# A change to a kernel

A Trainium2 kernel in Tile. Each change is traced through the code before it is run; then its result is given, and at the end why.

## The inputs

From the reference program:

~~~python
kernel_name = 'mk_sandwich_d1_jaxref_r4_83e46d'
_drawn_inputs = setup_inputs
def setup_inputs(seed: int=0):
    np.random.seed(seed)
    _w = jnp.asarray
    def _L0_attn_setup():
        import jax, jax.numpy as jnp
        import numpy as np
        D_MODEL = 256
        NUM_HEADS = 16
        HEAD_DIM = D_MODEL // NUM_HEADS
        key = jax.random.key(seed)
        ks = jax.random.split(key, 5)
        B, S = (1, 1024)
        scale = 0.02
        return {'x': jax.random.normal(ks[0], (B, S, D_MODEL), dtype=jnp.float32), 'w_q': jax.random.normal(ks[1], (D_MODEL, D_MODEL), dtype=jnp.float32) * scale, 'w_k': jax.random.normal(ks[2], (D_MODEL, D_MODEL), dtype=jnp.float32) * scale, 'w_v': jax.random.normal(ks[3], (D_MODEL, D_MODEL), dtype=jnp.float32) * scale, 'w_o': jax.random.normal(ks[4], (D_MODEL, D_MODEL), dtype=jnp.float32) * scale}
    _L0_attn_in = _L0_attn_setup()
    def _L0_ffn_setup():
        import jax, jax.numpy as jnp
        import numpy as np
        DIM = 256
        def _reference_tuple_inner(x, W_r, W_k, W_v, mu_r, mu_k):
            B, T, C = x.shape
            x_prev = jnp.concatenate([jnp.zeros((B, 1, C), x.dtype), x[:, :-1, :]], axis=1)
            xr = mu_r * x + (1.0 - mu_r) * x_prev
            xk = mu_k * x + (1.0 - mu_k) * x_prev
            r = jax.nn.sigmoid(jnp.einsum('btc,dc->btd', xr, W_r))
            k = jnp.einsum('btc,dc->btd', xk, W_k)
            k_act = jnp.square(jax.nn.relu(k))
            out = r * jnp.einsum('btc,dc->btd', k_act, W_v)
            new_state = x[:, -1, :]
            return (out, new_state)
        key = jax.random.key(seed)
        ks = jax.random.split(key, 6)
        B, T, C = (8, 512, DIM)
        x = jax.random.normal(ks[0], (B, T, C), dtype=jnp.float32)
        s = 1.0 / np.sqrt(C)
        W_r = jax.random.uniform(ks[1], (C, C), jnp.float32, -s, s)
        W_k = jax.random.uniform(ks[2], (C, C), jnp.float32, -s, s)
        W_v = jax.random.uniform(ks[3], (C, C), jnp.float32, -s, s)
        mu_r = jax.random.uniform(ks[4], (C,), jnp.float32)
        mu_k = jax.random.uniform(ks[5], (C,), jnp.float32)
        return {'x': x, 'W_r': W_r, 'W_k': W_k, 'W_v': W_v, 'mu_r': mu_r, 'mu_k': mu_k}
    _L0_ffn_in = _L0_ffn_setup()
    _d = {'L0_attn_x': _L0_attn_in['x'], 'L0_attn_w_q': _L0_attn_in['w_q'], 'L0_attn_w_k': _L0_attn_in['w_k'], 'L0_attn_w_v': _L0_attn_in['w_v'], 'L0_attn_w_o': _L0_attn_in['w_o'], 'L0_ffn_W_r': _L0_ffn_in['W_r'], 'L0_ffn_W_k': _L0_ffn_in['W_k'], 'L0_ffn_W_v': _L0_ffn_in['W_v'], 'L0_ffn_mu_r': _L0_ffn_in['mu_r'], 'L0_ffn_mu_k': _L0_ffn_in['mu_k']}
    _x0 = _d['L0_attn_x']
    _d['L0_attn_x'] = jax.random.normal(jax.random.fold_in(jax.random.key(seed), 1), (8, 1024, 256), dtype=_x0.dtype)
    del _x0
    return _d
def setup_inputs(seed=0):
    import zlib
    import numpy as np
    out = dict(_drawn_inputs(seed))
    spreads = {}
    factors = {}
    for name, (base, spread) in spreads.items():
        noise = np.random.default_rng([zlib.crc32(name.encode()), seed]).standard_normal(out[name].shape)
        drawn = base * np.exp(spread * noise) if base else spread * noise
        out[name] = jnp.asarray(drawn.astype(out[name].dtype))
    for name, factor in factors.items():
        out[name] = (out[name] * factor).astype(out[name].dtype)
    return out
~~~

## The kernel

This version passes the check below.

~~~python
from collections import deque
from contextlib import ExitStack
import concourse.bass as bass
import concourse.tile as tile
from concourse import mybir
from concourse.masks import make_block_diagonal, make_identity
from concourse._compat import with_exitstack
F32 = mybir.dt.float32
F32R = mybir.dt.float32r
BF16 = mybir.dt.bfloat16
I32 = mybir.dt.int32
AF = mybir.ActivationFunctionType
ALU = mybir.AluOpType
AX = mybir.AxisListType
PSUM = bass.MemoryType.PSUM
DRAM = bass.MemoryType.DRAM
PE = mybir.EngineType.PE
EPS = 1e-5
BOUND_FREE = 30.0
BOUND_LIMIT = 49.0
TINY = 1e-37
QPIECE = (0, 0, 1, 0, 2, 1)
KPIECE = (0, 1, 0, 2, 0, 1)
WQ, WK, WV, WO, WR, WKF, WVF = range(7)
@with_exitstack
def tile_sandwich(
    ctx: ExitStack,
    tc: tile.TileContext,
    x: bass.AP,
    wT: bass.AP,
    mu: bass.AP,
    out: bass.AP,
):
    nc = tc.nc
    B, T, D = x.shape
    P = 128
    H, HD = 16, 16
    NKT = T // P
    NQH = T // 512
    NC = 2
    HC = H // NC
    CORE = H * HD // NC
    cpool = ctx.enter_context(tc.tile_pool(name="cpool", bufs=1))
    dpool = ctx.enter_context(tc.tile_pool(name="dpool", bufs=2, space=DRAM))
    xp = ctx.enter_context(tc.tile_pool(name="xp", bufs=1))
    t4 = ctx.enter_context(tc.tile_pool(name="t4", bufs=6))
    t2 = ctx.enter_context(tc.tile_pool(name="t2", bufs=2))
    pp = ctx.enter_context(tc.tile_pool(name="pp", bufs=5))
    sm = ctx.enter_context(tc.tile_pool(name="sm", bufs=4))
    ps_s = ctx.enter_context(tc.tile_pool(name="ps_s", bufs=3, space=PSUM))
    ps_u = ctx.enter_context(tc.tile_pool(name="ps_u", bufs=1, space=PSUM))
    ps_d = ctx.enter_context(tc.tile_pool(name="ps_d", bufs=1, space=PSUM))
    ident = cpool.tile([P, P], F32, name="ident")
    make_identity(nc, ident)
    bdiag = cpool.tile([P, P], F32, name="bdiag")
    make_block_diagonal(nc, bdiag, HD)
    npow = cpool.tile([P, 4], F32, name="npow")
    nc.gpsimd.memset(npow, -0.5)
    ppow = cpool.tile([P, 8], F32, name="ppow")
    nc.gpsimd.memset(ppow, 0.5)
    mu_sb = cpool.tile([P, 2, 2], F32, name="mu_sb")
    nc.sync.dma_start(mu_sb, mu)
    QS = [cpool.tile([97, HC, 512], BF16, name=f"qs{i}") for i in range(3)]
    KS = [cpool.tile([97, HC, T], BF16, name=f"ks{c}") for c in range(NC)]
    V = [cpool.tile([P, NKT, H, 32], F32, name=f"v{i}") for i in range(2)]
    for qs in QS:
        nc.gpsimd.memset(qs[96:97], 1.0)
    wh = cpool.tile([P, 7, 2, D], F32R, name="wh")
    wl = cpool.tile([P, 7, 2, D], F32R, name="wl")
    flag = cpool.tile([P, 1], I32, name="flag")
    def dense_ps(name):
        return ps_d.tile([P, 512], F32, tag="d", name=name)
    def rows(t, b, lo, n):
        return t[bass.ds(b, 1), lo : lo + n, :].rearrange(
            "o (t p) d -> p (o t) d", p=P
        )
    def load_x(b, half, name):
        t = xp.tile([P, 4, D], F32, tag="x", name=name)
        nc.sync.dma_start(
            t, rows(x, b, half * 512, 512)
        )
        return t
    def row_stats(src, n, eps, name):
        st = sm.tile([P, n, 6], F32, tag="st", name=f"st_{name}")
        mv = sm.tile([P, n, 2], F32, tag="mv", name=f"mv_{name}")
        for i in range(n):
            nc.vector.bn_stats(st[:, i, :], src(i))
        for i in range(n):
            nc.vector.bn_aggr(mv[:, i, :], st[:, i, :])
        ve = sm.tile([P, n, 1], F32, tag="ve", name=f"ve_{name}")
        nc.vector.tensor_scalar(ve, mv[:, :, 1:2], eps, None, op0=ALU.add)
        rs = sm.tile([P, n, 1], F32, tag="rs", name=f"rs_{name}")
        nc.gpsimd.tensor_tensor(
            rs, ve, npow[:, 0:n].rearrange("p (n o) -> p n o", o=1), op=ALU.pow
        )
        return mv, rs
    def normalise(dst, src, mv, rs, i):
        nc.vector.tensor_scalar(
            dst, src, mv[:, i, 0:1], rs[:, i, 0:1], op0=ALU.subtract, op1=ALU.mult
        )
    def mm3(ps, ah, al, bh, bl):
        prods = [(ah, bh), (ah, bl), (al, bh)]
        n = 0
        for a, b_ in prods:
            for cc in range(2):
                nc.tensor.matmul(ps, a(cc), b_(cc), start=(n == 0), stop=(n == 5))
                n += 1
    def pre_half(b, half, dst, vt, nm):
        st = {}
        def load():
            xt = load_x(b, half, f"x_{nm}")
            mv, rs = row_stats(lambda i: xt[:, i, :], 4, EPS, f"a{nm}")
            for i in range(4):
                normalise(xt[:, i, :], xt[:, i, :], mv, rs, i)
            st["x"] = xt
        def transp(cc):
            if cc == 0:
                load()
                st["h"] = t4.tile([P, 2, 512], F32R, tag="t4", name=f"n1h_{nm}")
                st["l"] = t4.tile([P, 2, 512], F32R, tag="t4", name=f"n1l_{nm}")
            ps = dense_ps(f"tp_{nm}_{cc}")
            for i in range(4):
                nc.tensor.transpose(
                    ps[:, i * P : i * P + P], st["x"][:, i, cc * P : cc * P + P], ident
                )
            nc.scalar.copy(st["h"][:, cc, :], ps)
            nc.vector.tensor_sub(st["l"][:, cc, :], ps, st["h"][:, cc, :].bitcast(F32))
        def qk(which, c):
            w = WQ if which == 0 else WK
            ps = dense_ps(f"qk_{nm}_{which}{c}")
            sl = slice(c * P, c * P + P)
            mm3(
                ps,
                lambda cc: wh[:, w, cc, sl],
                lambda cc: wl[:, w, cc, sl],
                lambda cc: st["h"][:, cc, :],
                lambda cc: st["l"][:, cc, :],
            )
            pc = t2.tile([P, 3, 512], BF16, tag="pc", name=f"pc_{nm}_{which}{c}")
            nc.scalar.copy(pc[:, 0, :], ps)
            r = t2.tile([P, 512], F32, tag="r", name=f"r_{nm}_{which}{c}")
            nc.vector.tensor_sub(r, ps, pc[:, 0, :])
            nc.vector.tensor_copy(pc[:, 1, :], r)
            nc.gpsimd.tensor_sub(pc[:, 2, :], r, pc[:, 1, :])
            nc.sync.dma_start(dst[which][c][:, :, half * 512 : half * 512 + 512], pc)
        def vv(pr):
            ps = dense_ps(f"v_{nm}_{pr}")
            for i in range(2):
                tt = 2 * pr + i
                sl = slice(tt * P, tt * P + P)
                mm3(
                    ps[:, i * D : i * D + D],
                    lambda cc: st["h"][:, cc, sl],
                    lambda cc: st["l"][:, cc, sl],
                    lambda cc: wh[:, WV, cc, :],
                    lambda cc: wl[:, WV, cc, :],
                )
            kt = half * 4 + 2 * pr
            nc.vector.tensor_copy(
                vt[:, kt : kt + 2, :, 0:HD].rearrange("p k h d -> p (k h) d"),
                ps.rearrange("p (n d) -> p n d", d=HD),
            )
        jobs = [lambda cc=cc: transp(cc) for cc in range(2)]
        for c in range(NC):
            jobs += [lambda c=c: qk(1, c), lambda c=c: qk(0, c)]
        jobs += [lambda pr=pr: vv(pr) for pr in range(2)]
        return jobs
    def load_k(dst, c, halves=(slice(0, 1024),)):
        for sl in halves:
            for j in range(6):
                nc.sync.dma_start(
                    KS[c][16 * j : 16 * j + 16, :, sl],
                    dst[1][c][:, KPIECE[j], sl].rearrange("(h d) t -> d h t", d=HD),
                )
    def load_q(dst, c, qh, slot):
        for j in range(6):
            nc.sync.dma_start(
                QS[slot][16 * j : 16 * j + 16, :, :],
                dst[0][c][:, QPIECE[j], qh * 512 : qh * 512 + 512].rearrange(
                    "(h d) t -> d h t", d=HD
                ),
            )
    def piece_dram(nm):
        return [
            [
                dpool.tile([P, 3, T], BF16, tag=f"pd{w}{c}", name=f"pd_{nm}_{w}{c}")
                for c in range(NC)
            ]
            for w in range(2)
        ]
    def evacuate_u(u, ud, hg, nm):
        ub = t2.tile([P, 512], F32, tag="ub", name=f"ub_{nm}")
        nc.vector.tensor_copy(ub, u)
        nc.sync.dma_start(ud[hg], ub)
    def post_half(b, half, ud, prev_last, nm):
        st = {}
        def combine():
            udr = ud.rearrange("g (j r) t -> (g j) r t", r=32)
            ls = sm.tile([P, 64], F32, tag="ls", name=f"ls_{nm}")
            nc.sync.dma_start(
                ls, udr[:, 16, :].rearrange("h (a t) -> h a t", t=64)
            )
            uc = t4.tile([P, 2, 512], F32, tag="t4", name=f"uc_{nm}")
            for c in range(NC):
                nc.sync.dma_start(
                    uc[:, c, :],
                    udr[c * HC : c * HC + HC, 0:HD, :],
                )
            nc.vector.tensor_scalar(ls, ls, TINY, None, op0=ALU.max)
            nc.vector.reciprocal(ls, ls)
            rd = dpool.tile([H, 512], F32, tag="rd", name=f"rd_{nm}")
            nc.sync.dma_start(rd.rearrange("h (a t) -> h a t", t=64), ls)
            lb = t4.tile([P, 2, 512], F32, tag="t4", name=f"lb_{nm}")
            for c in range(NC):
                nc.sync.dma_start(
                    lb[:, c, :],
                    rd[c * HC : c * HC + HC, :]
                    .rearrange("h (o t) -> h o t", o=1)
                    .to_broadcast([HC, HD, 512]),
                )
            nc.gpsimd.tensor_mul(uc, uc, lb)
            ah = t4.tile([P, 2, 512], F32R, tag="t4", name=f"ah_{nm}")
            al = t4.tile([P, 2, 512], F32R, tag="t4", name=f"al_{nm}")
            nc.scalar.copy(ah, uc)
            nc.gpsimd.tensor_sub(al, uc, ah.bitcast(F32))
            st["ah"], st["al"] = ah, al
            xt = xp.tile([P, 4, D], F32, tag="x1", bufs=2, name=f"x1_{nm}")
            nc.sync.dma_start(
                xt,
                rows(x, b, half * 512, 512),
            )
            st["x"] = xt
            st["n2"] = t4.tile([P, 4, D], F32, tag="t4", name=f"n2_{nm}")
        def oproj(pr):
            if pr == 0:
                combine()
            ps = dense_ps(f"o_{nm}_{pr}")
            for i in range(2):
                tt = 2 * pr + i
                sl = slice(tt * P, tt * P + P)
                mm3(
                    ps[:, i * D : i * D + D],
                    lambda cc: st["ah"][:, cc, sl],
                    lambda cc: st["al"][:, cc, sl],
                    lambda cc: wh[:, WO, cc, :],
                    lambda cc: wl[:, WO, cc, :],
                )
            y = t2.tile([P, 2, D], F32, tag="y", name=f"y_{nm}_{pr}")
            nc.scalar.copy(y, ps.rearrange("p (n d) -> p n d", d=D))
            mv, rs = row_stats(lambda i: y[:, i, :], 2, EPS, f"b{nm}{pr}")
            for i in range(2):
                normalise(y[:, i, :], y[:, i, :], mv, rs, i)
            x1 = st["x"][:, 2 * pr : 2 * pr + 2, :]
            nc.gpsimd.tensor_add(x1, x1, y)
            mv, rs = row_stats(lambda i: x1[:, i, :], 2, EPS, f"c{nm}{pr}")
            for i in range(2):
                normalise(st["n2"][:, 2 * pr + i, :], x1[:, i, :], mv, rs, i)
        def transp(cc):
            if cc == 0:
                st["nt"] = t4.tile([P, 2, 513], F32, tag="nt", bufs=1, name=f"nt_{nm}")
                st["dl"] = t4.tile([P, 2, 512], F32, tag="t4", name=f"dl_{nm}")
                for f in range(2):
                    st["h", f] = t4.tile([P, 2, 512], F32R, tag="t4", name=f"mh_{nm}_{f}")
                    st["l", f] = t4.tile([P, 2, 512], F32R, tag="t4", name=f"ml_{nm}_{f}")
                if half == 0:
                    nc.gpsimd.memset(st["nt"][:, :, 0:1], 0.0)
                else:
                    nc.gpsimd.tensor_copy(st["nt"][:, :, 0:1], prev_last)
            ps = dense_ps(f"t2_{nm}_{cc}")
            for i in range(4):
                nc.tensor.transpose(
                    ps[:, i * P : i * P + P], st["n2"][:, i, cc * P : cc * P + P], ident
                )
            nt = st["nt"][:, cc, :]
            nc.scalar.copy(nt[:, 1:513], ps)
            if half == 0:
                nc.gpsimd.tensor_copy(prev_last[:, cc, :], nt[:, 512:513])
            dl = st["dl"][:, cc, :]
            nc.gpsimd.tensor_sub(dl, nt[:, 1:513], nt[:, 0:512])
            for f in range(2):
                mx = t2.tile([P, 512], F32, tag="mx", name=f"mx_{nm}_{cc}{f}")
                nc.vector.scalar_tensor_tensor(
                    mx, dl, mu_sb[:, f, cc : cc + 1], nt[:, 0:512], op0=ALU.mult, op1=ALU.add
                )
                nc.scalar.copy(st["h", f][:, cc, :], mx)
                nc.gpsimd.tensor_sub(
                    st["l", f][:, cc, :], mx, st["h", f][:, cc, :].bitcast(F32)
                )
        def rproj(pr):
            ps = dense_ps(f"r_{nm}_{pr}")
            for i in range(2):
                tt = 2 * pr + i
                sl = slice(tt * P, tt * P + P)
                mm3(
                    ps[:, i * D : i * D + D],
                    lambda cc: st["h", 0][:, cc, sl],
                    lambda cc: st["l", 0][:, cc, sl],
                    lambda cc: wh[:, WR, cc, :],
                    lambda cc: wl[:, WR, cc, :],
                )
            th = t2.tile([P, 512], F32, tag="th", bufs=2, name=f"th_{nm}_{pr}")
            nc.scalar.activation(th, ps, AF.Tanh, scale=0.5)
            st["th", pr] = th
        def kproj(dc):
            if dc == 0:
                st["kh"] = t4.tile([P, 2, 512], F32R, tag="t4", name=f"kh_{nm}")
                st["kl"] = t4.tile([P, 2, 512], F32R, tag="t4", name=f"kl_{nm}")
            ps = dense_ps(f"k_{nm}_{dc}")
            sl = slice(dc * P, dc * P + P)
            mm3(
                ps,
                lambda cc: wh[:, WKF, cc, sl],
                lambda cc: wl[:, WKF, cc, sl],
                lambda cc: st["h", 1][:, cc, :],
                lambda cc: st["l", 1][:, cc, :],
            )
            rl = t2.tile([P, 512], F32, tag="mx", name=f"rl_{nm}_{dc}")
            nc.scalar.activation(rl, ps, AF.Relu)
            kk = t2.tile([P, 512], F32, tag="r", name=f"kk_{nm}_{dc}")
            nc.gpsimd.tensor_mul(kk, rl, rl)
            nc.vector.tensor_copy(st["kh"][:, dc, :], kk)
            nc.vector.tensor_sub(
                st["kl"][:, dc, :], kk, st["kh"][:, dc, :].bitcast(F32)
            )
        def vproj(pr):
            ps = dense_ps(f"f_{nm}_{pr}")
            for i in range(2):
                tt = 2 * pr + i
                sl = slice(tt * P, tt * P + P)
                mm3(
                    ps[:, i * D : i * D + D],
                    lambda cc: st["kh"][:, cc, sl],
                    lambda cc: st["kl"][:, cc, sl],
                    lambda cc: wh[:, WVF, cc, :],
                    lambda cc: wl[:, WVF, cc, :],
                )
            f2 = t2.tile([P, 2, D], F32, tag="y", name=f"f2_{nm}_{pr}")
            nc.vector.scalar_tensor_tensor(
                f2.rearrange("p n d -> p (n d)"),
                st["th", pr],
                1.0,
                ps,
                op0=ALU.add,
                op1=ALU.mult,
            )
            mv, rs = row_stats(lambda i: f2[:, i, :], 2, 4.0 * EPS, f"d{nm}{pr}")
            for i in range(2):
                normalise(f2[:, i, :], f2[:, i, :], mv, rs, i)
            x1 = st["x"][:, 2 * pr : 2 * pr + 2, :]
            nc.gpsimd.tensor_add(x1, x1, f2)
            lo = half * 512 + pr * 256
            nc.sync.dma_start(
                rows(out, b, lo, 256), x1
            )
        jobs = []
        for fn in (oproj, transp, rproj, kproj, vproj):
            jobs += [lambda fn=fn, i=i: fn(i) for i in range(2)]
        return jobs
    def weights():
        for m in (WK, WQ, WV, WO, WR, WKF, WVF):
            s = t2.tile([P, 2, D], F32, tag="y", name=f"ws_{m}")
            nc.sync.dma_start(s, wT[:, m])
            nc.scalar.copy(wh[:, m], s)
            nc.vector.tensor_sub(wl[:, m], s, wh[:, m].bitcast(F32))
    def shift_rows():
        ok = sm.tile([P, NC, 8], F32, tag="ok", bufs=1, name="ok")
        for c in range(NC):
            sl = slice(c * P, c * P + P)
            g = []
            for m in (WQ, WK):
                gp = dense_ps(f"g_{c}_{m}")
                mm3(
                    gp[:, 0:P],
                    lambda cc: wh[:, m, cc, sl],
                    lambda cc: wl[:, m, cc, sl],
                    lambda cc: wh[:, m, cc, sl],
                    lambda cc: wl[:, m, cc, sl],
                )
                gs = t2.tile([P, P], F32, tag="r", name=f"gs_{c}_{m}")
                nc.vector.tensor_copy(gs, gp[:, 0:P])
                g.append(gs)
            nc.vector.tensor_mul(g[0], g[0], bdiag)
            nc.vector.tensor_mul(g[0], g[0], g[1])
            rs = sm.tile([P, 1], F32, tag="rsum", name=f"rsum_{c}")
            nc.vector.tensor_reduce(rs, g[0], axis=AX.X, op=ALU.add)
            rs32 = t2.tile([P, 32], F32, tag="mx", name=f"rs32_{c}")
            nc.vector.tensor_copy(rs32, rs.to_broadcast([P, 32]))
            hp = dense_ps(f"hp_{c}")
            nc.tensor.matmul(
                hp[96:128, 0:8],
                rs32,
                bdiag.rearrange("p (h d) -> p h d", d=HD)[:, :, 0],
                start=True,
                stop=True,
                tile_position=(0, 96),
            )
            fs = sm.tile([P, 8], F32, tag="fs", name=f"fs_{c}")
            nc.vector.tensor_copy(fs[96:97], hp[96:97, 0:8])
            nc.gpsimd.tensor_tensor(fs[96:97], fs[96:97], ppow[96:97], op=ALU.pow)
            nc.vector.tensor_scalar(
                ok[96:97, c, :], fs[96:97], BOUND_LIMIT / 64.0, None, op0=ALU.is_le
            )
            nc.vector.tensor_scalar(
                fs[96:97], fs[96:97], -256.0, 4.0 * BOUND_FREE, op0=ALU.mult, op1=ALU.add
            )
            nc.vector.tensor_scalar(fs[96:97], fs[96:97], 0.0, None, op0=ALU.min)
            nc.vector.tensor_copy(
                KS[c][96:97, :, :],
                fs[96:97].rearrange("p (h o) -> p h o", o=1).to_broadcast([1, HC, T]),
            )
        om = sm.tile([P, 1], F32, tag="om", bufs=1, name="om")
        nc.vector.tensor_reduce(
            om[96:97], ok[96:97].rearrange("p c h -> p (c h)"), axis=AX.X, op=ALU.min
        )
        nc.vector.tensor_scalar(
            om[96:97], om[96:97], -1.0, 1.0, op0=ALU.mult, op1=ALU.add
        )
        nc.vector.tensor_copy(flag[96:97], om[96:97])
    for vt in V:
        nc.gpsimd.memset(
            vt.rearrange("p k h r -> p (k h) r")[:, :, HD:32], 1.0
        )
    with tc.manual_schedule(engines={PE}):
        weights()
        pd = piece_dram("0")
        for half in range(2):
            for i, j in enumerate(pre_half(0, half, pd, V[0], f"0{half}")):
                j()
                if half == 0 and i == 3:
                    shift_rows()
        two = (slice(0, 512), slice(512, 1024))
        load_k(pd, 0, two)
        load_q(pd, 0, 0, 0)
        load_q(pd, 0, 1, 1)
        load_k(pd, 1)
        LAG = 1
        step = 0
        pend = deque()
        queue = deque()
        def run_av():
            fn = pend.popleft()
            fn()
        def unit(b, c, qh, g, slot, ud, hook):
            ctxu = {}
            for kt in range(NKT):
                pts = []
                for pr in range(2):
                    s = ps_s.tile([P, 1024], F32, tag="s", name=f"s_{b}{c}{qh}{g}{kt}{pr}")
                    for i in range(2):
                        hl = 4 * g + 2 * pr + i
                        nc.tensor.matmul(
                            s[:, i * 512 : i * 512 + 512],
                            KS[c][:, hl, kt * P : kt * P + P],
                            QS[slot][:, hl, :],
                            start=True,
                            stop=True,
                        )
                    pt = pp.tile([P, 1024], F32, tag="p", name=f"p_{b}{c}{qh}{g}{kt}{pr}")
                    nc.scalar.activation(pt, s, AF.Exp, scale=0.25)
                    pts.append(pt)
                def av(kt=kt, pts=pts):
                    if kt == 0:
                        ctxu["u"] = ps_u.tile([P, 512], F32, tag="u", name=f"u_{b}{c}{qh}{g}")
                    u = ctxu["u"]
                    for j in range(4):
                        nc.tensor.matmul(
                            u[32 * j : 32 * j + 32, :],
                            V[b % 2][:, kt, c * HC + 4 * g + j, :],
                            pts[j // 2][:, (j % 2) * 512 : (j % 2) * 512 + 512],
                            start=(kt == 0),
                            stop=(kt == NKT - 1),
                            tile_position=(0, 32 * j),
                        )
                    if kt == NKT - 1:
                        evacuate_u(u, ud, 2 * c + g, f"{b}{c}{qh}{g}")
                pend.append(av)
                while len(pend) > LAG:
                    run_av()
                hook()
        prev_last = [
            sm.tile([P, 2, 1], F32, tag="pl", bufs=2, name=f"pl_{i}") for i in range(2)
        ]
        posts = []
        uds = {}
        for b in range(B):
            for qh in range(NQH):
                uds[b, qh] = dpool.tile([4, P, 512], F32, tag="ud", bufs=4, name=f"ud_{b}{qh}")
            last = b == B - 1
            if last:
                units = [(c, qh, g) for qh in range(NQH) for c in range(NC) for g in range(2)]
            else:
                units = [(c, qh, g) for c in range(NC) for qh in range(NQH) for g in range(2)]
            pre = []
            if not last:
                pdn = piece_dram(f"{b + 1}")
                for half in range(2):
                    pre += pre_half(b + 1, half, pdn, V[(b + 1) % 2], f"{b + 1}{half}")
            post = []
            if b > 0:
                for half in range(2):
                    post += post_half(
                        b - 1, half, uds[b - 1, half], prev_last[(b - 1) % 2], f"{b - 1}{half}"
                    )
            merged = []
            i = j = 0
            while i < len(pre) or j < len(post):
                if i < len(pre):
                    merged.append(pre[i])
                    i += 1
                if j < len(post):
                    merged.append(post[j])
                    j += 1
            queue = deque(merged)
            total = len(merged)
            st = {"n": 0, "done": 0}
            span = 30 if last else 56
            def hook():
                st["n"] += 1
                want = min(total, (st["n"] * total + span - 1) // span)
                while st["done"] < want:
                    queue.popleft()()
                    st["done"] += 1
            for ui, (c, qh, g) in enumerate(units):
                if last and ui == 5:
                    q7 = post_half(b, 0, uds[b, 0], prev_last[b % 2], f"{b}0")
                    queue = deque(q7)
                    total, span = len(q7), 22
                    st["n"] = st["done"] = 0
                if not last and b > 0 and ui == 0:
                    load_k(pd, 1)
                if ui % 2 == 0:
                    pi = ui // 2
                    if pi < 2:
                        c2, q2, _ = units[ui + 4]
                        load_q(pd, c2, q2, (4 * b + pi + 2) % 3)
                unit(b, c, qh, g, (4 * b + ui // 2) % 3, uds[b, qh], hook)
                if not last and ui == 6:
                    load_q(pdn, 0, 0, (4 * b + 4) % 3)
                if not last and ui == 7:
                    load_k(pdn, 0)
                    c2, q2 = (0, 1) if b + 1 < B - 1 else (1, 0)
                    load_q(pdn, c2, q2, (4 * b + 5) % 3)
            if not last:
                pd = pdn
                if b + 1 == B - 1:
                    load_k(pd, 1)
        while pend:
            run_av()
        for j in post_half(B - 1, 1, uds[B - 1, 1], prev_last[(B - 1) % 2], f"{B - 1}1"):
            j()
    def general_unit(c, qh, g, slot, ud):
        u = ps_u.tile([P, 512], F32, tag="u", name="gu")
        for j in range(4):
            hl = 4 * g + j
            for qt in range(4):
                s = ps_s.tile([P, 1024], F32, tag="s", name="gs")
                for i in range(2):
                    nc.tensor.matmul(
                        s[:, i * 512 : i * 512 + 512],
                        QS[slot][0:96, hl, qt * P : qt * P + P],
                        KS[c][0:96, hl, i * 512 : i * 512 + 512],
                        start=True,
                        stop=True,
                    )
                nm = sm.tile([P, 1], F32, tag="gm", name="gm")
                nc.vector.tensor_reduce(nm, s, axis=AX.X, op=ALU.max)
                nc.vector.tensor_scalar(nm, nm, -0.25, None, op0=ALU.mult)
                pt = pp.tile([P, 1024], F32, tag="p", name="gp")
                nc.scalar.activation(pt, s, AF.Exp, scale=0.25, bias=nm)
                pT = pp.tile([P, 1024], F32, tag="p", name="gpt")
                for i in range(2):
                    ps = dense_ps("gt")
                    for k in range(4):
                        nc.tensor.transpose(
                            ps[:, k * P : k * P + P],
                            pt[:, i * 512 + k * P : i * 512 + k * P + P],
                            ident,
                        )
                    nc.vector.tensor_copy(pT[:, i * 512 : i * 512 + 512], ps)
                for kt in range(NKT):
                    nc.tensor.matmul(
                        u[32 * j : 32 * j + 32, qt * P : qt * P + P],
                        V[0][:, kt, c * HC + hl, :],
                        pT[:, kt * P : kt * P + P],
                        start=(kt == 0),
                        stop=(kt == NKT - 1),
                        tile_position=(0, 32 * j),
                    )
        evacuate_u(u, ud, 2 * c + g, "g")
    bad = nc.values_load(flag[96:97, 0:1], min_val=0, max_val=1)
    with tc.If(bad != 0):
        with tc.For_i(0, B, 1) as b:
            pdg = piece_dram("g")
            for half in range(2):
                for j in pre_half(b, half, pdg, V[0], f"g{half}"):
                    j()
            udg = [
                dpool.tile([4, P, 512], F32, tag="ud", bufs=4, name=f"ud_g{i}")
                for i in range(NQH)
            ]
            for c in range(NC):
                load_k(pdg, c)
                for qh in range(NQH):
                    load_q(pdg, c, qh, qh)
                    for g in range(2):
                        general_unit(c, qh, g, qh, udg[qh])
            plg = sm.tile([P, 2, 1], F32, tag="pl", bufs=2, name="pl_g")
            for qh in range(NQH):
                for j in post_half(b, qh, udg[qh], plg, f"g{qh}"):
                    j()
_INS = ["x", "wT", "mu"]
_OUTS = [((8, 1024, 256), "float32")]
def kernel(**inputs):
    import numpy as np
    import concourse.bacc as _bacc
    import concourse.tile as _tile
    from concourse import mybir as _mybir
    from concourse.bass_utils import run_bass_kernel_spmd as _run
    names = ["attn_w_q", "attn_w_k", "attn_w_v", "attn_w_o", "ffn_W_r", "ffn_W_k", "ffn_W_v"]
    ws = np.stack([np.asarray(inputs["L0_" + n]).T for n in names])
    wT = np.ascontiguousarray(ws.reshape(7, 2, 128, 256).transpose(2, 0, 1, 3))
    ms = np.stack([np.asarray(inputs["L0_ffn_mu_r"]), np.asarray(inputs["L0_ffn_mu_k"])])
    mu = np.ascontiguousarray(ms.reshape(2, 2, 128).transpose(2, 0, 1))
    data = {"x": np.ascontiguousarray(inputs["L0_attn_x"]), "wT": wT, "mu": mu}
    nc = _bacc.Bacc("TRN2", target_bir_lowering=False, num_devices=1)
    arrays, args = {}, []
    for name in _INS:
        a = data[name]
        arrays[f"in_{name}_dram"] = a
        args.append(nc.dram_tensor(f"in_{name}_dram", a.shape, _mybir.dt.from_np(a.dtype), kind="ExternalInput").ap())
    for i, (shape, dtype) in enumerate(_OUTS):
        dt = _mybir.dt.from_np(np.dtype(dtype))
        args.append(nc.dram_tensor(f"out_{i}_dram", shape, dt, kind="ExternalOutput").ap())
    with _tile.TileContext(nc) as tc:
        tile_sandwich(tc, *args)
    r = _run(nc, [arrays], core_ids=[0])
    return r.results[0]["out_0_dram"]
~~~

## The check

Each version is built for the chip and then run in the instruction-level simulator with its race detector on. The run must end, and the outputs must be finite and agree with the reference within bounds. A version can fail by a data race, a semaphore race, a deadlock, NaN or inf, wrong values, a read of memory that it has not written, or a refusal by the build. The simulator fills memory that was never written with NaN and refuses most reads of bytes that still belong to an earlier tile. Tile gives a tile its slot at its first write; tiles of one tag take their slots in the order in which the code first writes them, while other ready work may be reordered; a deadlock over slots is found when the kernel is built.

## Change 1, to the kernel above

~~~diff
--- before.py
+++ after.py
@@ -62,13 +62,18 @@
     nc.sync.dma_start(mu_sb, mu)
     QS = [cpool.tile([97, HC, 512], BF16, name=f"qs{i}") for i in range(3)]
     KS = [cpool.tile([97, HC, T], BF16, name=f"ks{c}") for c in range(NC)]
-    V = [cpool.tile([P, NKT, H, 32], F32, name=f"v{i}") for i in range(2)]
+    VW = HD + 1
+    V = [cpool.tile([P, NKT, H * VW + HD], F32, name=f"v{i}") for i in range(2)]
     for qs in QS:
         nc.gpsimd.memset(qs[96:97], 1.0)
     wh = cpool.tile([P, 7, 2, D], F32R, name="wh")
     wl = cpool.tile([P, 7, 2, D], F32R, name="wl")
     flag = cpool.tile([P, 1], I32, name="flag")
+    print("FREE", tile.free_sbuf_bytes_per_partition(tc))
+    wide = {"on": True}
     def dense_ps(name):
+        if wide["on"]:
+            return ps_s.tile([P, 1024], F32, tag="s", name=name)[:, 0:512]
         return ps_d.tile([P, 512], F32, tag="d", name=name)
     def rows(t, b, lo, n):
         return t[bass.ds(b, 1), lo : lo + n, :].rearrange(
@@ -115,9 +120,8 @@
             st["x"] = xt
         def transp(cc):
             if cc == 0:
-                load()
-                st["h"] = t4.tile([P, 2, 512], F32R, tag="t4", name=f"n1h_{nm}")
-                st["l"] = t4.tile([P, 2, 512], F32R, tag="t4", name=f"n1l_{nm}")
+                st["h"] = t4.tile([P, 2, 512], F32R, tag="n1", bufs=2, name=f"n1h_{nm}")
+                st["l"] = t4.tile([P, 2, 512], F32R, tag="n1", bufs=2, name=f"n1l_{nm}")
             ps = dense_ps(f"tp_{nm}_{cc}")
             for i in range(4):
                 nc.tensor.transpose(
@@ -157,13 +161,17 @@
                 )
             kt = half * 4 + 2 * pr
             nc.vector.tensor_copy(
-                vt[:, kt : kt + 2, :, 0:HD].rearrange("p k h d -> p (k h) d"),
-                ps.rearrange("p (n d) -> p n d", d=HD),
-            )
-        jobs = [lambda cc=cc: transp(cc) for cc in range(2)]
-        for c in range(NC):
-            jobs += [lambda c=c: qk(1, c), lambda c=c: qk(0, c)]
-        jobs += [lambda pr=pr: vv(pr) for pr in range(2)]
+                vt[:, kt : kt + 2, 0 : H * VW].rearrange("p k (h d) -> p k h d", d=VW)[
+                    :, :, :, 0:HD
+                ],
+                ps.rearrange("p (k h d) -> p k h d", k=2, d=HD),
+            )
+        jobs = {"prep": load}
+        for i in range(2):
+            jobs["t", i] = lambda i=i: transp(i)
+            jobs["k", i] = lambda i=i: qk(1, i)
+            jobs["q", i] = lambda i=i: qk(0, i)
+            jobs["v", i] = lambda i=i: vv(i)
         return jobs
     def load_k(dst, c, halves=(slice(0, 1024),)):
         for sl in halves:
@@ -180,6 +188,8 @@
                     "(h d) t -> d h t", d=HD
                 ),
             )
+    def v_and_ones(vt, kt, h):
+        return vt[:, kt, h * VW : h * VW + 32]
     def piece_dram(nm):
         return [
             [
@@ -232,8 +242,6 @@
             st["x"] = xt
             st["n2"] = t4.tile([P, 4, D], F32, tag="t4", name=f"n2_{nm}")
         def oproj(pr):
-            if pr == 0:
-                combine()
             ps = dense_ps(f"o_{nm}_{pr}")
             for i in range(2):
                 tt = 2 * pr + i
@@ -352,12 +360,10 @@
             nc.sync.dma_start(
                 rows(out, b, lo, 256), x1
             )
-        jobs = []
-        for fn in (oproj, transp, rproj, kproj, vproj):
-            jobs += [lambda fn=fn, i=i: fn(i) for i in range(2)]
-        return jobs
-    def weights():
-        for m in (WK, WQ, WV, WO, WR, WKF, WVF):
+        jobs = [lambda fn=fn, i=i: fn(i) for fn in (oproj, transp, rproj, kproj, vproj) for i in range(2)]
+        return [combine] + jobs
+    def weights(*ms):
+        for m in ms:
             s = t2.tile([P, 2, D], F32, tag="y", name=f"ws_{m}")
             nc.sync.dma_start(s, wT[:, m])
             nc.scalar.copy(wh[:, m], s)
@@ -405,9 +411,16 @@
             )
             nc.vector.tensor_scalar(fs[96:97], fs[96:97], 0.0, None, op0=ALU.min)
             nc.vector.tensor_copy(
-                KS[c][96:97, :, :],
-                fs[96:97].rearrange("p (h o) -> p h o", o=1).to_broadcast([1, HC, T]),
-            )
+                KS[c][96:97, :, 0:P],
+                fs[96:97].rearrange("p (h o) -> p h o", o=1).to_broadcast([1, HC, P]),
+            )
+            for h in range(0, HC, 4):
+                nc.sync.dma_start(
+                    KS[c][96:97, h : h + 4, P:T].rearrange("p h (r t) -> p h r t", t=P),
+                    KS[c][96:97, h : h + 4, 0:P]
+                    .rearrange("p h (r t) -> p h r t", t=P)
+                    .to_broadcast([1, 4, T // P - 1, P]),
+                )
         om = sm.tile([P, 1], F32, tag="om", bufs=1, name="om")
         nc.vector.tensor_reduce(
             om[96:97], ok[96:97].rearrange("p c h -> p (c h)"), axis=AX.X, op=ALU.min
@@ -417,137 +430,156 @@
         )
         nc.vector.tensor_copy(flag[96:97], om[96:97])
     for vt in V:
+        nc.gpsimd.memset(vt[:, :, H * VW :], 0.0)
         nc.gpsimd.memset(
-            vt.rearrange("p k h r -> p (k h) r")[:, :, HD:32], 1.0
+            vt[:, :, 0 : H * VW].rearrange("p k (h d) -> p k h d", d=VW)[:, :, :, HD:VW], 1.0
         )
+    def attention(b, c, qh, g, slot, ud, pend, hook):
+        acc = {}
+        for kt in range(NKT):
+            pts = []
+            for pr in range(2):
+                s = ps_s.tile([P, 1024], F32, tag="s", name=f"s_{b}{c}{qh}{g}{kt}{pr}")
+                for i in range(2):
+                    hl = 4 * g + 2 * pr + i
+                    nc.tensor.matmul(
+                        s[:, i * 512 : i * 512 + 512],
+                        KS[c][:, hl, kt * P : kt * P + P],
+                        QS[slot][:, hl, :],
+                        start=True,
+                        stop=True,
+                    )
+                pt = pp.tile([P, 1024], F32, tag="p", name=f"p_{b}{c}{qh}{g}{kt}{pr}")
+                nc.scalar.activation(pt, s, AF.Exp, scale=0.25)
+                pts.append(pt)
+            def av(kt=kt, pts=pts):
+                if kt == 0:
+                    acc["u"] = ps_u.tile([P, 512], F32, tag="u", name=f"u_{b}{c}{qh}{g}")
+                u = acc["u"]
+                for j in range(4):
+                    nc.tensor.matmul(
+                        u[32 * j : 32 * j + 32, :],
+                        v_and_ones(V[b % 2], kt, c * HC + 4 * g + j),
+                        pts[j // 2][:, (j % 2) * 512 : (j % 2) * 512 + 512],
+                        start=(kt == 0),
+                        stop=(kt == NKT - 1),
+                        tile_position=(0, 32 * j),
+                    )
+                if kt == NKT - 1:
+                    evacuate_u(u, ud, 2 * c + g, f"{b}{c}{qh}{g}")
+            pend.append(av)
+            hook()
+    def units_of(b):
+        if b == B - 1:
+            return [(c, qh, g) for qh in range(NQH) for c in range(NC) for g in range(2)]
+        return [(c, qh, g) for c in range(NC) for qh in range(NQH) for g in range(2)]
+    STEPS = 8 * NKT
+    UNIT = NKT
+    pds, pres, uds, pls, agenda = {}, {}, {}, {}, []
+    def at(step, fn):
+        agenda.append((step, len(agenda), fn))
+    def start_pre(b):
+        pds[b] = piece_dram(f"{b}")
+        pres[b] = [pre_half(b, h, pds[b], V[b % 2], f"{b}{h}") for h in range(2)]
+    def plan_pre(b, first, gap):
+        order = ["t0", "t1", "k0", "q0", "k1", "q1", "v0", "v1"]
+        for half in range(2):
+            for i, o in enumerate(order):
+                t = first + gap * (8 * half + i)
+                if i == 0:
+                    if half == 0:
+                        at(t - 4.5, lambda: start_pre(b))
+                    at(t - 4, lambda half=half: pres[b][half]["prep"]())
+                at(t, lambda half=half, o=o: pres[b][half][o[0], int(o[1])]())
+    def plan_post(b, half, first, gap, lead=7):
+        box = []
+        def begin():
+            if half == 0:
+                pls[b] = sm.tile([P, 2, 1], F32, tag="pl", bufs=2, name=f"pl_{b}")
+            box.extend(post_half(b, half, uds[b, half], pls[b], f"{b}{half}"))
+            box[0]()
+        at(first - lead, begin)
+        for i in range(10):
+            at(first + gap * i, lambda i=i: box[1 + i]())
+    halves = (slice(0, 512), slice(512, 1024))
     with tc.manual_schedule(engines={PE}):
-        weights()
-        pd = piece_dram("0")
-        for half in range(2):
-            for i, j in enumerate(pre_half(0, half, pd, V[0], f"0{half}")):
-                j()
-                if half == 0 and i == 3:
-                    shift_rows()
-        two = (slice(0, 512), slice(512, 1024))
-        load_k(pd, 0, two)
-        load_q(pd, 0, 0, 0)
-        load_q(pd, 0, 1, 1)
-        load_k(pd, 1)
+        start_pre(0)
+        weights(WK, WQ)
+        p0 = pres[0]
+        p0[0]["prep"]()
+        p0[0]["t", 0]()
+        p0[0]["t", 1]()
+        p0[0]["k", 0]()
+        p0[0]["q", 0]()
+        p0[1]["prep"]()
+        shift_rows()
+        p0[1]["t", 0]()
+        p0[1]["t", 1]()
+        p0[1]["k", 0]()
+        load_k(pds[0], 0, halves)
+        load_q(pds[0], 0, 0, 0)
+        weights(WV)
+        p0[0]["v", 0]()
+        p0[0]["v", 1]()
+        at(0, p0[1]["v", 0])
+        at(1, p0[1]["v", 1])
+        at(2, p0[1]["q", 0])
+        at(2.5, lambda: load_q(pds[0], 0, 1, 1))
+        at(2.6, lambda: weights(WO, WR, WKF, WVF))
+        for i, (hf, w) in enumerate(((0, "k"), (1, "k"), (0, "q"), (1, "q"))):
+            at(4 + 2 * i, p0[hf][w, 1])
+        at(9, lambda: load_k(pds[0], 1))
+        for b in range(B):
+            t0 = STEPS * b
+            if b > 0:
+                at(t0 - 9, lambda b=b: load_k(pds[b], 0))
+                at(t0 - 0.5, lambda b=b: load_k(pds[b], 1))
+            for pi in range(4):
+                n = 4 * b + pi
+                if n >= 2:
+                    c, qh, _ = units_of(b)[2 * pi]
+                    at(
+                        2 * UNIT * (n - 2) + 1,
+                        lambda b=b, c=c, qh=qh, n=n: load_q(pds[b], c, qh, n % 3),
+                    )
+            if b + 1 < B:
+                if b == 0:
+                    plan_pre(1, 16, 2.4)
+                else:
+                    plan_pre(b + 1, t0 + 2, 3.3)
+            if b < B - 2:
+                plan_post(b, 0, t0 + 57, 3.1)
+                plan_post(b, 1, t0 + STEPS + 25, 3.1)
+            elif b == B - 2:
+                plan_post(b, 0, t0 + 57, 2.2)
+                plan_post(b, 1, t0 + STEPS + 15, 2.4)
+            else:
+                plan_post(b, 0, t0 + 41, 2.2)
+        agenda.sort(key=lambda e: (e[0], e[1]))
+        agenda_q = deque(agenda)
+        wide["on"] = False
         LAG = 1
-        step = 0
         pend = deque()
-        queue = deque()
-        def run_av():
-            fn = pend.popleft()
-            fn()
-        def unit(b, c, qh, g, slot, ud, hook):
-            ctxu = {}
-            for kt in range(NKT):
-                pts = []
-                for pr in range(2):
-                    s = ps_s.tile([P, 1024], F32, tag="s", name=f"s_{b}{c}{qh}{g}{kt}{pr}")
-                    for i in range(2):
-                        hl = 4 * g + 2 * pr + i
-                        nc.tensor.matmul(
-                            s[:, i * 512 : i * 512 + 512],
-                            KS[c][:, hl, kt * P : kt * P + P],
-                            QS[slot][:, hl, :],
-                            start=True,
-                            stop=True,
-                        )
-                    pt = pp.tile([P, 1024], F32, tag="p", name=f"p_{b}{c}{qh}{g}{kt}{pr}")
-                    nc.scalar.activation(pt, s, AF.Exp, scale=0.25)
-                    pts.append(pt)
-                def av(kt=kt, pts=pts):
-                    if kt == 0:
-                        ctxu["u"] = ps_u.tile([P, 512], F32, tag="u", name=f"u_{b}{c}{qh}{g}")
-                    u = ctxu["u"]
-                    for j in range(4):
-                        nc.tensor.matmul(
-                            u[32 * j : 32 * j + 32, :],
-                            V[b % 2][:, kt, c * HC + 4 * g + j, :],
-                            pts[j // 2][:, (j % 2) * 512 : (j % 2) * 512 + 512],
-                            start=(kt == 0),
-                            stop=(kt == NKT - 1),
-                            tile_position=(0, 32 * j),
-                        )
-                    if kt == NKT - 1:
-                        evacuate_u(u, ud, 2 * c + g, f"{b}{c}{qh}{g}")
-                pend.append(av)
-                while len(pend) > LAG:
-                    run_av()
-                hook()
-        prev_last = [
-            sm.tile([P, 2, 1], F32, tag="pl", bufs=2, name=f"pl_{i}") for i in range(2)
-        ]
-        posts = []
-        uds = {}
+        clock = {"n": 0}
+        def hook():
+            while agenda_q and agenda_q[0][0] <= clock["n"]:
+                agenda_q.popleft()[2]()
+            while len(pend) > LAG:
+                pend.popleft()()
+            clock["n"] += 1
         for b in range(B):
             for qh in range(NQH):
                 uds[b, qh] = dpool.tile([4, P, 512], F32, tag="ud", bufs=4, name=f"ud_{b}{qh}")
-            last = b == B - 1
-            if last:
-                units = [(c, qh, g) for qh in range(NQH) for c in range(NC) for g in range(2)]
-            else:
-                units = [(c, qh, g) for c in range(NC) for qh in range(NQH) for g in range(2)]
-            pre = []
-            if not last:
-                pdn = piece_dram(f"{b + 1}")
-                for half in range(2):
-                    pre += pre_half(b + 1, half, pdn, V[(b + 1) % 2], f"{b + 1}{half}")
-            post = []
-            if b > 0:
-                for half in range(2):
-                    post += post_half(
-                        b - 1, half, uds[b - 1, half], prev_last[(b - 1) % 2], f"{b - 1}{half}"
-                    )
-            merged = []
-            i = j = 0
-            while i < len(pre) or j < len(post):
-                if i < len(pre):
-                    merged.append(pre[i])
-                    i += 1
-                if j < len(post):
-                    merged.append(post[j])
-                    j += 1
-            queue = deque(merged)
-            total = len(merged)
-            st = {"n": 0, "done": 0}
-            span = 30 if last else 56
-            def hook():
-                st["n"] += 1
-                want = min(total, (st["n"] * total + span - 1) // span)
-                while st["done"] < want:
-                    queue.popleft()()
-                    st["done"] += 1
-            for ui, (c, qh, g) in enumerate(units):
-                if last and ui == 5:
-                    q7 = post_half(b, 0, uds[b, 0], prev_last[b % 2], f"{b}0")
-                    queue = deque(q7)
-                    total, span = len(q7), 22
-                    st["n"] = st["done"] = 0
-                if not last and b > 0 and ui == 0:
-                    load_k(pd, 1)
-                if ui % 2 == 0:
-                    pi = ui // 2
-                    if pi < 2:
-                        c2, q2, _ = units[ui + 4]
-                        load_q(pd, c2, q2, (4 * b + pi + 2) % 3)
-                unit(b, c, qh, g, (4 * b + ui // 2) % 3, uds[b, qh], hook)
-                if not last and ui == 6:
-                    load_q(pdn, 0, 0, (4 * b + 4) % 3)
-                if not last and ui == 7:
-                    load_k(pdn, 0)
-                    c2, q2 = (0, 1) if b + 1 < B - 1 else (1, 0)
-                    load_q(pdn, c2, q2, (4 * b + 5) % 3)
-            if not last:
-                pd = pdn
-                if b + 1 == B - 1:
-                    load_k(pd, 1)
+            for ui, (c, qh, g) in enumerate(units_of(b)):
+                attention(b, c, qh, g, (4 * b + ui // 2) % 3, uds[b, qh], pend, hook)
+        while agenda_q:
+            agenda_q.popleft()[2]()
         while pend:
-            run_av()
-        for j in post_half(B - 1, 1, uds[B - 1, 1], prev_last[(B - 1) % 2], f"{B - 1}1"):
+            pend.popleft()()
+        wide["on"] = True
+        for j in post_half(B - 1, 1, uds[B - 1, 1], pls[B - 1], f"{B - 1}1"):
             j()
+        wide["on"] = False
     def general_unit(c, qh, g, slot, ud):
         u = ps_u.tile([P, 512], F32, tag="u", name="gu")
         for j in range(4):
@@ -580,7 +612,7 @@
                 for kt in range(NKT):
                     nc.tensor.matmul(
                         u[32 * j : 32 * j + 32, qt * P : qt * P + P],
-                        V[0][:, kt, c * HC + hl, :],
+                        v_and_ones(V[0], kt, c * HC + hl),
                         pT[:, kt * P : kt * P + P],
                         start=(kt == 0),
                         stop=(kt == NKT - 1),
@@ -592,7 +624,7 @@
         with tc.For_i(0, B, 1) as b:
             pdg = piece_dram("g")
             for half in range(2):
-                for j in pre_half(b, half, pdg, V[0], f"g{half}"):
+                for j in pre_half(b, half, pdg, V[0], f"g{half}").values():
                     j()
             udg = [
                 dpool.tile([4, P, 512], F32, tag="ud", bufs=4, name=f"ud_g{i}")
~~~

### Trace

1. Hunks in order.
   - V becomes `[P, NKT, H * VW + HD]` with VW = 17, that is 288 columns per kt instead of 512.
   - A `print("FREE", tile.free_sbuf_bytes_per_partition(tc))` is added, and `wide`, which sends `dense_ps` to ps_s tag "s".
   - Inside `pre_half.transp` the pair h/l moves from tag "t4" (6 slots) to tag "n1" with `bufs=2`, and `load()` becomes job "prep".
   - `vv` writes the 17-wide layout, and jobs become a dict.
   - `v_and_ones` reads 32 columns from h*17.
   - `combine` becomes the first job of post_half, and `weights` takes a list.
   - `shift_rows` fills KS row 96 with a small copy plus DMAs.
   - V memsets follow the new layout.
   - The schedule becomes an agenda of timed jobs, with a hand-written prologue.
   - The general path uses `v_and_ones` and `.values()`.

2. V layout. Does a 32-column read stay inside the tile? For h = 15 the read is columns 255 to 286, and the tile has 288. Columns 272 to 287 are zeroed by `nc.gpsimd.memset(vt[:, :, H * VW :], 0.0)`. Ones sit at h*17+16, so output row 16 of each 32-row group is still the denominator that `udr[:, 16, :]` reads. Rows 17 to 31 hold the next head's values and nobody uses them. `vv` writes `[P, 2, 16, 16]` from a PSUM view of the same shape. Legal, and in bounds.

3. KS row 96. The copy fills 0:128 for eight heads. Two DMAs then copy `h : h + 4` into 128:1024, seen as r = 7 blocks of 128; the source has r = 1 and is broadcast to 7. Shapes are `[1, 4, 7, 128]` on both sides, and source and destination columns are disjoint. `load_k` writes rows 0 to 95 only, so row 96 is written once, before the attention matmuls read it, and Tile tracks that dependence. Nothing is left open here.

4. `dense_ps` in wide mode. The returned slice is 512 fp32, one 2 KiB bank of a two-bank tile. The `hp[96:128, 0:8]` output keeps its place. ps_s has three slots, each released after its evacuating reads. That holds only if those reads can run, which leads to the writes into "n1".

5. Tag "n1". Question: how many n1 tiles are live at once, against two slots? Each half allocates two, `n1h_{nm}` and `n1l_{nm}`, both `bufs=2`, so one half's pair fills the tag. Half 1's pair can be placed only after all readers of half 0's pair are done. The PE readers of half 0's h/l are `qk(0|1, 0|1)` and `vv(0|1)` of that half, six PE jobs in all.

6. Prologue, walked in PE order, since the whole block is under `tc.manual_schedule(engines={PE})`:
   - `p0[0]["t", 0]`, `p0[0]["t", 1]`: n1h_00 and n1l_00 take both slots.
   - `p0[0]["k", 0]`, `p0[0]["q", 0]`: two of the six readers.
   - `shift_rows()`: its gram and hp matmuls, no n1.
   - `p0[1]["t", 0]`: `nc.scalar.copy(st["h"][:, cc, :], ps)` is the first write of n1h_01 and needs a slot.
   - `p0[1]["t", 1]`: transposes into another ps_s slot.
   - `p0[1]["k", 0]`: its matmuls read n1h_01 and n1l_01.
   - Only afterwards `p0[0]["v", 0]` and `p0[0]["v", 1]`.
   - Later still `at(4 + 2 * i, p0[hf][w, 1])`: i = 0 gives half 0 "k",1 at 4, and i = 2 gives half 0 "q",1 at 8.

7. Can half 0's slots be free when n1h_01 is written? Four readers of n1h_00 and n1l_00 remain: v0, v1, k1, q1 of half 0. All of them stand behind `p0[1]["k", 0]` on the PE. That job waits for the ScalarE copy into n1h_01, the copy waits for a slot, and the slot waits for `p0[0]["v", 0]` and the rest. With PE order fixed by the manual schedule, nothing can bring v0 forward. The ring is closed: PE k0 of half 1, then the n1 slot, then the later PE jobs of half 0, then PE k0 of half 1.

8. Could the "t4" pool's `bufs=6` apply instead? The tile call itself names `bufs=2` with its own tag, in the same form as the "nt" tile with `bufs=1`; two slots it is. In the earlier version half 0 ran all its jobs before half 1 began, and the tag held six, so this overlap is new with the prologue.

9. Steady state, for comparison. `plan_pre` orders t0, t1, k0, q0, k1, q1, v0, v1 of half 0 and only then half 1, at `first + gap * (8 * half + i)`. For b = 1, first 16, gap 2.4: half 0 v1 at 32.8, half 1 t0 at 35.2. Two slots suffice there. Batch 0's last n1 reader is half 1 "q",1 at step 10, before 16. The failure is confined to the prologue.

10. Tag "x", one slot. Half 1's prep comes after half 0's transposes in the prologue; in `plan_pre` half 1's prep is at 31.2, after t1 of half 0 at 18.4. It closes.

11. "t4" with six slots in `post_half`. uc, lb, ah, al, n2, dl fill six; h0, l0, h1, l1 take the slots of uc, lb, ah, al, whose readers (combine and oproj) precede on the PE; kh and kl follow n2 and dl. Half 1's combine at 64+25-7 = 82 for b = 0 starts before half 0's last job at 84.9, but its first PE job is at 89, so the PE is not blocked behind it. No ring here.

12. General path. Dict insertion order is prep, t0, k0, q0, v0, t1, ... so `qk(1, 0)` reads `st["h"][:, 1, :]` before `transp(1)` writes it. This is a real fault in code under `tc.If(bad != 0)`. It bites at run time only if the flag is set, and with weights scaled by 0.02 the bound is not expected to be exceeded. It ranks below the ring, which needs no branch.

13. The helper `free_sbuf_bytes_per_partition` has its definition outside the printed lines, and no verdict rests on it.

14. Weighing. The ring of step 7 holds on every schedule, because PE order is fixed and two slots cannot hold four live tiles. It should be met when the build assigns slots, before any value is computed. The misordered general path is second and probably never runs. Forecast: a deadlock over the "n1" slots, at n1h_01.

Verdict before the run: it deadlocks (chance of passing: 4 in 100).

### Result

The version deadlocked.

~~~text
DeadlockException: Deadlock detected!
Tile n1h_01_291 (needed by I-298, InstTensorCopy from kernel.py::130) is waiting for a slot of tag 'n1' of pool 't4' (bufs=2); all of that tag's slots are held by n1h_00_152, n1l_00_153.
Tile x_11_1088 (needed by I-1089, InstDMACopy from kernel.py::84) is waiting for a slot of tag 'x' of pool 'xp' (bufs=1); all of that tag's slots are held by x_10_688.
Tile x1_10_3192 (needed by I-3193, InstDMACopy from kernel.py::238) is waiting for a slot of tag 'x1' of pool 'xp' (bufs=2); all of that tag's slots are held by x1_00_1502, x1_01_2314.
If the tiles on a line above must be live at the same time, raise bufs= for their tag or give some of them another tag.
  line 666, in kernel: with _tile.TileContext(nc) as tc:
~~~

## Trying a fix

Step 7 found this ring: n1h_01_291 waits on tag 'n1' (bufs=2), held by n1h_00_152 and n1l_00_153; the x_11_1088 and x1_10_3192 lines follow from it. Batch 0's second pair needs other slots. Two misorderings are mended too: step 12's, and the load_q at step 1.

~~~diff
--- before.py
+++ after.py
@@ -121,6 +121,7 @@
         def transp(cc):
             if cc == 0:
-                st["h"] = t4.tile([P, 2, 512], F32R, tag="n1", bufs=2, name=f"n1h_{nm}")
-                st["l"] = t4.tile([P, 2, 512], F32R, tag="n1", bufs=2, name=f"n1l_{nm}")
+                tag, nb = ("t4", 6) if nm == "01" else ("n1", 2)
+                st["h"] = t4.tile([P, 2, 512], F32R, tag=tag, bufs=nb, name=f"n1h_{nm}")
+                st["l"] = t4.tile([P, 2, 512], F32R, tag=tag, bufs=nb, name=f"n1l_{nm}")
             ps = dense_ps(f"tp_{nm}_{cc}")
             for i in range(4):
@@ -170,4 +171,5 @@
         for i in range(2):
             jobs["t", i] = lambda i=i: transp(i)
+        for i in range(2):
             jobs["k", i] = lambda i=i: qk(1, i)
             jobs["q", i] = lambda i=i: qk(0, i)
@@ -540,5 +542,5 @@
                     c, qh, _ = units_of(b)[2 * pi]
                     at(
-                        2 * UNIT * (n - 2) + 1,
+                        max(2 * UNIT * (n - 2) + 1, 9),
                         lambda b=b, c=c, qh=qh, n=n: load_q(pds[b], c, qh, n % 3),
                     )
~~~

The pair of half 1 takes two of six idle "t4" slots; its last reader is at step 10 and the first combine at 50, so no SBUF is added. The load for n = 2 now follows half 0's q1 at step 8, which writes what it reads, and precedes its use at 32. Both transposes of the general path come first. The other counts seem to close; a race or value fault unseen until now remains the risk. Chance of passing: 84 in 100.

The patched version was refused by the build.

~~~text
ValueError: Unable to balance aps with more than 3 dims for APs ks0_104 and ks0_104 with shapes [1, 4, 7, 128] and [1, 4, 7, 128]; aps [[8192, 1], [1024, 4], [128, 7], [1, 128]] and [[8192, 1], [1024, 4], [0, 7], [1, 128]]
  Generated at kernel.py:420
  line 668, in kernel: with _tile.TileContext(nc) as tc:
~~~

### A second try, on top of the first

The deadlock of the first try is gone; another fault that it hid shows. The build refuses the row-96 DMA in shift_rows, which step 3 had passed after comparing shapes alone. Both sides are [1, 4, 7, 128], four dims, and the message allows three. The destination's [128, 7], [1, 128] could merge into one run of 896, but the source's broadcast [0, 7], [1, 128] cannot, so head, block and column stay separate beside the partition. The change added this DMA in place of a VectorE broadcast. A repair that stays with DMA needs transfers of at most three dims that still fill columns 128 to 1023 of all eight heads. One copy per 128-column block, from columns 0 to 127, gives [1, 8, 128] on both sides and needs no broadcast; seven cover 896 columns, for each c.

~~~diff
--- before.py
+++ after.py
@@ -417,10 +417,7 @@
                 fs[96:97].rearrange("p (h o) -> p h o", o=1).to_broadcast([1, HC, P]),
             )
-            for h in range(0, HC, 4):
+            for lo in range(P, T, P):
                 nc.sync.dma_start(
-                    KS[c][96:97, h : h + 4, P:T].rearrange("p h (r t) -> p h r t", t=P),
-                    KS[c][96:97, h : h + 4, 0:P]
-                    .rearrange("p h (r t) -> p h r t", t=P)
-                    .to_broadcast([1, 4, T // P - 1, P]),
+                    KS[c][96:97, :, lo : lo + P], KS[c][96:97, :, 0:P]
                 )
         om = sm.tile([P, 1], F32, tag="om", bufs=1, name="om")
~~~

Each access now has three dims with equal counts, so the refusal should end for c = 0 and c = 1. Source and destination columns are disjoint, and the seven blocks do not overlap, so for the data that these DMAs touch, Tile has only the wait on the VectorE copy to place before them. The DMAs rise from two to seven per c, with no new tile. The remaining risk is a race or a wrong value in the new agenda, which no run has reached yet. Chance of passing: 85 in 100.

The patched version passed the check.

The run confirms that no slot ring and no refused DMA remain; the patched version was not run on a chip. The patch cures both faults and keeps the new prologue. Given up are the two-slot "n1" tag for one pair, eight steps of lead for the `load_q` with n = 2, and two DMAs per c, now seven. The `load_q` delay and the general-path order were never tested alone, so neither is proven.

## Why change 1 failed

Slots: where the PE order is fixed, a tile can take a slot only if every PE job that the freeing of the slot waits for precedes the first PE job that needs the new tile. The order comes from `tc.manual_schedule(engines={PE})`. The starting kernel ran every job of half 0 before half 1, with these tiles in the six-slot "t4" tag.

DMA: equal shapes are not enough. The access patterns, after such merging as both sides allow, must keep within the dims that the build can balance. The starting kernel filled row 96 with one VectorE `tensor_copy`, so no DMA carried the broadcast.

On a chip. The build stops while the instructions are being ordered, so no program exists and nothing reaches a chip.

The trace in hindsight. Steps 6 and 7 decided the first result, and they hold: four readers of half 0's pair stand behind `p0[1]["k", 0]`. The message settles step 8: `bufs=2` does apply to the tag inside pool t4.

Step 3 compared shapes and closed with "Nothing is left open here"; it did not count the DMA's dims, and the deadlock hid the refusal.

Also missed: for n = 2, `2 * UNIT * (n - 2) + 1` is step 1, so `load_q` reads `pds[0][0][1]` before `p0[0]["q", 1]` writes it at step 8. No run showed that fault.

Step 12's misordering is mended in the patched version, where both transposes come first in the dict. Whether its branch was ever taken is not shown.

To carry over. When jobs are reordered under a fixed PE order, or their tiles move to a tag with fewer slots, list each tile's last reader and check that every PE job that the freeing of a slot waits for precedes, in PE order, the first PE job needing the next tile. For moved loads, compare their agenda step with that of the job that writes the data. For a copy turned into a DMA, count the dims of both access patterns as well as comparing their shapes.
